# A change to a kernel

A Trainium2 kernel in raw Bass. Each change is traced through the code before it is run; then its result is given, and at the end why.

## The reference

~~~python
import numpy as np
import jax
import jax.numpy as jnp
def _softmax(x, axis=-1):
    return jax.nn.softmax(x, axis=axis)
def _gelu(x):
    return jax.nn.gelu(x, approximate=True)
def _silu(x):
    return jax.nn.silu(x)
def _sigmoid(x):
    return jax.nn.sigmoid(x)
def _layernorm(x, axis=-1, eps=1e-05):
    m = jnp.mean(x, axis=axis, keepdims=True)
    v = jnp.var(x, axis=axis, keepdims=True)
    return (x - m) / jnp.sqrt(v + eps)
def _scatter_add(tgt, idx, src, axis=0):
    return tgt.at[idx].add(src)
def _segment_sum(src, seg, n):
    return jax.ops.segment_sum(src, seg, n)
kernel_name = 'mk_adj_preln_d1_adj_r2_1dba7e'
def setup_inputs(seed: int=0):
    np.random.seed(seed)
    _w = jnp.asarray
    def _rec_inputs():
        import jax
        import jax.numpy as jnp
        _gk = jax.random.key(seed)
        x = -0.0002928 + 1 * jax.random.normal(jax.random.fold_in(_gk, 1), (4096, 256), jnp.float32)
        _a = jax.random.bernoulli(jax.random.fold_in(_gk, 2), 0.000488281, (4096, 4096))
        _a = jnp.logical_or(_a, jnp.swapaxes(_a, -1, -2))
        _a = jnp.logical_or(_a, jnp.eye(4096, dtype=bool))
        _af = _a.astype(jnp.float32)
        _af = _af * jax.random.uniform(jax.random.fold_in(_gk, 3), (4096, 4096), jnp.float32, 0.05, 1)
        adj = _af
        return (x, adj)
    x, adj = _rec_inputs()
    def _L0_gnn_setup():
        import jax, jax.numpy as jnp
        import numpy as np
        N = 4096
        DIN = 256
        DOUT = 256
        key = jax.random.key(seed)
        k1, k2, k3 = jax.random.split(key, 3)
        x = jax.random.normal(k1, (N, DIN), dtype=jnp.float32)
        adj = jax.random.uniform(k2, (N, N), dtype=jnp.float32)
        W = jax.random.normal(k3, (DIN, DOUT), dtype=jnp.float32) * (1.0 / np.sqrt(DIN))
        b = jnp.zeros((DOUT,), dtype=jnp.float32)
        return {'x': x, 'adj': adj, 'W': W, 'b': b}
    _L0_gnn_all = _L0_gnn_setup()
    _L0_gnn_in = {k: v for k, v in _L0_gnn_all.items() if k in ('W', 'b')}
    del _L0_gnn_all
    return {'x': x, 'adj': adj, 'L0_gnn_W': _L0_gnn_in['W'], 'L0_gnn_b': _L0_gnn_in['b']}
def reference(x, adj, L0_gnn_W, L0_gnn_b):
    import jax
    import jax.numpy as jnp
    def _L0_gnn_ref(x, adj, W, b):
        import jax, jax.numpy as jnp
        import numpy as np
        N = 4096
        DIN = 256
        DOUT = 256
        rowsum = adj.sum(axis=1)
        d_inv_sqrt = jnp.where(rowsum > 0, rowsum ** (-0.5), 0.0)
        normalized_adj = d_inv_sqrt[:, None] * adj * d_inv_sqrt[None, :]
        support = normalized_adj @ x
        out = support @ W + b
        return jax.nn.relu(out)
    h = jnp.maximum(_layernorm(x, axis=-1), 0.0)
    x = x + _L0_gnn_ref(h, adj, L0_gnn_W, L0_gnn_b)
    return x
_drawn_inputs = setup_inputs
def setup_inputs(seed=0):
    import zlib
    import numpy as np
    out = dict(_drawn_inputs(seed))
    spreads = {'L0_gnn_b': (0.0, 0.1)}
    factors = {}
    for name, (base, spread) in spreads.items():
        noise = np.random.default_rng([zlib.crc32(name.encode()), seed]).standard_normal(out[name].shape)
        drawn = base * np.exp(spread * noise) if base else spread * noise
        out[name] = jnp.asarray(drawn.astype(out[name].dtype))
    for name, factor in factors.items():
        out[name] = (out[name] * factor).astype(out[name].dtype)
    return out
~~~

## The kernel

This version passes the check below.

~~~python
from contextlib import ExitStack
import numpy as np
import concourse.bass as bass
from concourse import mybir
ALU = mybir.AluOpType
ACT = mybir.ActivationFunctionType
F32 = mybir.dt.float32
F32R = mybir.dt.float32r
P = 128
DMA = 16
EPS = 1e-5
TINY = float(np.finfo(np.float32).tiny)
PW = 512
BW = PW // P
SLOT = 4
WIDTHS = [2] * 14 + [4]
NP = 8
NB = 32
STEPS = len(WIDTHS)
LAST = STEPS - 1
FIRST = [sum(WIDTHS[:k]) for k in range(STEPS)]
NARROW = [w == 2 for w in WIDTHS]
RAW = 7
NC = NB // BW
EARLY = 6
HELD = 2
WARM = 20
def panel_order(k):
    return list(range(HELD, NP)) + list(range(HELD)) if k in (0, LAST) else list(range(NP))
def slot_table():
    table = []
    for k, width in enumerate(WIDTHS):
        n = SLOT // width
        order = panel_order(k)
        for q in range(NP // n):
            table.append((k, q, order[q * n:(q + 1) * n]))
    return table
SLOTS = slot_table()
BASE = [next(g for g, slot in enumerate(SLOTS) if slot[0] == k) for k in range(STEPS)]
def nat_table():
    table, m = [], EARLY
    for g in range(len(SLOTS)):
        end = min(EARLY + 2 + g + max(0, g - 20) // 8, 2 * NB)
        table.append(range(m, end))
        m = end
    return table
NATS = nat_table()
def summed_in(j):
    return next((g for g in range(len(SLOTS)) if 2 * j + 1 in NATS[g]), 0)
def scale_slots():
    table = {}
    for g, (k, q, _) in enumerate(SLOTS):
        for m in NATS[g]:
            if m % 2 and m // 2 >= RAW * BW:
                last = BASE[LAST] - 1
                table.setdefault(min(g + 2, last), []).append(m // 2)
    return table
MADE = scale_slots()
def slot_done(g):
    k, q, panels = SLOTS[g]
    return NP * k + (q + 1) * len(panels) if g >= 0 else 0
def pieces(g):
    return sum(2 if NARROW[k] else 1 for k, _, _ in SLOTS[:g + 1]) if g >= 0 else 0
def at_least(eng, sem, value):
    if value > 0:
        eng.wait_ge(sem, value)
def build(nc, x, x_t, adj, adj_t, w, b, d_dram, out):
    N, D = adj.shape[0], w.shape[0]
    FD = D // P
    HALF = N // 2
    LN = 5
    LA = 4
    RING = 3
    ROT = 2
    LX = 4
    adj_rows = adj.rearrange("(p j) (c k) -> j c p k", p=P, k=HALF)
    with ExitStack() as ctx:
        def sb(name, shape, dt=F32):
            return ctx.enter_context(nc.sbuf_tensor(name, shape, dt))
        def ps(name, shape):
            return ctx.enter_context(nc.psum_tensor(name, shape, F32))
        def sem(name):
            return ctx.enter_context(nc.semaphore(name))
        w_sb = sb("w_sb", [P, FD, D])
        b_sb = sb("b_sb", [P, FD])
        ident = sb("ident", [P, P])
        minus_half = sb("minus_half", [P, BW])
        stats = sb("stats", [P, NB, 6])
        mean2 = sb("mean2", [P, BW])
        mean_dif = sb("mean_dif", [P, BW])
        mean_dif2 = sb("mean_dif2", [P, BW])
        m2 = sb("m2", [P, BW])
        m2_eps = sb("m2_eps", [P, BW])
        var = sb("var", [P, BW])
        minus_mean = sb("minus_mean", [P, NB])
        rstd = sb("rstd", [P, NB])
        part = sb("part", [P, NB, 2])
        row_sum = sb("row_sum", [P, NB])
        row_safe = sb("row_safe", [P, NB])
        row_pos = sb("row_pos", [P, NB])
        row_pow = sb("row_pow", [P, NB])
        d = sb("d", [P, NB])
        s = sb("s", [P, NB])
        G = sb("G", [P, NB, 2, D], F32R)
        acc = sb("acc", [P, NP - HELD, FD, PW])
        nat = [sb(f"nat{e}", [P, HALF]) for e in range(LN)]
        at = [sb(f"at{e}", [P, SLOT, PW]) for e in range(LA)]
        hi = [sb(f"hi{e}", [P, SLOT, PW], F32R) for e in range(RING)]
        lo = [sb(f"lo{e}", [P, SLOT, PW], F32R) for e in range(RING)]
        turned = [sb(f"turned{e}", [P, BW * D]) for e in range(2)]
        def hT(c):
            return turned[c % 2][:, :].rearrange("p (f r) -> p f r", r=PW)
        def hW(c):
            return turned[c % 2][:, :].rearrange("p (t f) -> p t f", f=D)
        def h(c):
            if c < NP - HELD:
                flat = acc[:, c, :, :].rearrange("p f r -> p (f r)")
            else:
                e = c - (NP - HELD)
                flat = at[LA - 1][:, 2 * e:2 * e + 2, :].rearrange("p a k -> p (a k)")
            return flat.rearrange("p (t f) -> p t f", f=D)
        def d_row(i):
            n = HALF // PW
            return nat[i // n][:, i % n * PW:(i % n + 1) * PW]
        def x_out(pos):
            e = pos % LX
            flat = nat[2][:, e * BW * D:(e + 1) * BW * D] if e < 2 else turned[e - 2][:, :]
            return flat.rearrange("p (f r) -> p f r", r=PW)
        def total(pos):
            return acc[:, pos % (NP - HELD), :, :]
        held = [ps(f"held{e}", [P, FD, PW]) for e in range(HELD)]
        moved = [ps(f"moved{e}", [P, FD, PW]) for e in range(ROT)]
        x_landed = [sem(f"x_landed{e}") for e in range(NC)]
        w_landed = sem("w_landed")
        b_landed = sem("b_landed")
        nat_landed = [sem(f"nat_landed{e}") for e in range(LN)]
        at_landed = [sem(f"at_landed{e}") for e in range(LA)]
        d_saved = sem("d_saved")
        d_row_landed = [sem(f"d_row_landed{e}") for e in range(2)]
        x_out_landed = [sem(f"x_out_landed{e}") for e in range(LX)]
        consts_made = sem("consts_made")
        x_first = sem("x_first")
        mean_first = sem("mean_first")
        stats_made = sem("stats_made")
        mean_ready = sem("mean_ready")
        rstd_ready = sem("rstd_ready")
        h_ready = sem("h_ready")
        half_turned = sem("half_turned")
        half_hT_ready = sem("half_hT_ready")
        h_turned = sem("h_turned")
        hT_ready = sem("hT_ready")
        hW_done = sem("hW_done")
        hW_ready = sem("hW_ready")
        raw_hi_made = sem("raw_hi_made")
        raw_ready = sem("raw_ready")
        nat_summed = sem("nat_summed")
        s_ready = sem("s_ready")
        G_hi_made = sem("G_hi_made")
        G_ready = sem("G_ready")
        hi_ready = sem("hi_ready")
        lo_ready = sem("lo_ready")
        panel_done = sem("panel_done")
        half_done = sem("half_done")
        taken = sem("taken")
        scaled = sem("scaled")
        rectified = sem("rectified")
        out_ready = sem("out_ready")
        stored = [sem(f"stored{e}") for e in range(LX)]
        pool_step = sem("pool_step")
        uses = {}
        over = [None] * ROT
        def use(key, pair, signal, count):
            uses[key] = (pair, over[pair])
            over[pair] = (signal, count)
        for c in range(NC):
            use(("turn", c), c % ROT, hT_ready, c + 1)
        gathered = 0
        for k in range(STEPS):
            for pos, i in enumerate(panel_order(k)):
                if i >= HELD:
                    use(("panel", k, i), gathered % ROT, taken, gathered + 1)
                    gathered += 1
        def pair_of(key):
            return moved[uses[key][0]]
        def chunk_product(c):
            return held[c % HELD]
        def G_count(j):
            return j - RAW * BW + 1
        block = ctx.enter_context(nc.Block())
        @block.sync
        def _(sp):
            def load_x(c):
                sp.dma_start(h(c), x[c]).then_inc(x_landed[c], DMA)
            def save_d():
                sp.wait_ge(s_ready, NB)
                sp.dma_start(d_dram, d[:, :]).then_inc(d_saved, DMA)
            def spread_d():
                sp.wait_ge(d_saved, DMA)
                row = d_dram.rearrange("p j -> (p j)").rearrange("(o r) -> o r", o=1)
                for e in range(2):
                    half = row[:, e * HALF:(e + 1) * HALF]
                    sp.dma_start(nat[e][:, :], half.to_broadcast([P, HALF])).then_inc(d_row_landed[e], DMA)
            def load_nat(m):
                at_least(sp, nat_summed, m - LN + 1)
                sp.dma_start(nat[m % LN][:, :], adj_rows[m // 2, m % 2]).then_inc(nat_landed[m % LN], DMA)
            def load_slot(g):
                if g == LA - 1:
                    sp.wait_ge(h_turned, NC)
                at_least(sp, lo_ready, pieces(g - LA))
                sp.dma_start(at[g % LA][:, :, :], adj_t[g]).then_inc(at_landed[g % LA], DMA)
            half = BW // 2
            sp.dma_start(h(0)[:, 0:half, :], x[0][:, 0:half, :]).then_inc(x_first, DMA)
            sp.dma_start(w_sb[:, :, :], w.rearrange("(f p) n -> p f n", p=P)).then_inc(w_landed, DMA)
            sp.dma_start(h(0)[:, half:BW, :], x[0][:, half:BW, :]).then_inc(x_landed[0], DMA)
            load_x(1)
            for c in range(2, NC):
                load_x(c)
                if c < 7:
                    load_nat(c - 2)
            load_slot(0)
            load_nat(EARLY - 1)
            load_slot(1)
            sp.dma_start(b_sb[:, :], b).then_inc(b_landed, DMA)
            order = panel_order(LAST)
            for g, (k, q, _) in enumerate(SLOTS):
                if k == LAST and q == 1:
                    sp.wait_ge(nat_summed, 2 * NB)
                    sp.wait_ge(G_ready, G_count(NB - 1))
                    for pos in range(LX):
                        sp.dma_start(x_out(pos), x_t[order[pos]]).then_inc(x_out_landed[pos], DMA)
                if g == BASE[LAST]:
                    spread_d()
                for m in NATS[g]:
                    load_nat(m)
                if g == 0:
                    load_slot(2)
                if g + 3 < len(SLOTS):
                    load_slot(g + 3)
                if g == BASE[LAST] - 1:
                    save_d()
            for pos in range(NP - 1):
                sp.wait_ge(out_ready, pos + 1)
                sp.dma_start(out[order[pos]], x_out(pos)).then_inc(stored[pos % LX], DMA)
                if pos + LX < NP:
                    sp.wait_ge(stored[pos % LX], DMA * (pos // LX + 1))
                    sp.dma_start(x_out(pos), x_t[order[pos + LX]]).then_inc(x_out_landed[pos % LX], DMA)
            for f in range(FD):
                sp.wait_ge(out_ready, NP + f)
                sp.dma_start(out[order[NP - 1], :, f, :],
                             x_out(NP - 1)[:, f, :]).then_inc(stored[(NP - 1) % LX], DMA)
            for e in range(LX):
                pieces_stored = len(range(e, NP, LX)) + (FD - 1 if e == (NP - 1) % LX else 0)
                sp.wait_ge(stored[e], DMA * pieces_stored)
        @block.scalar
        def _(act):
            def sum_nat(m):
                act.wait_ge(nat_landed[m % LN], DMA * (m // LN + 1))
                nc.scalar.activation(nat[m % LN][:, :], nat[m % LN][:, :], ACT.Copy,
                                     accum_out=part[:, m // 2, m % 2:m % 2 + 1]).then_inc(nat_summed, 1)
            def round_slot(g):
                k = SLOTS[g][0]
                act.wait_ge(at_landed[g % LA], DMA * (g // LA + 1))
                at_least(act, panel_done, slot_done(g - RING))
                if not NARROW[k]:
                    nc.scalar.copy(hi[g % RING][:, :, :], at[g % LA][:, :, :]).then_inc(hi_ready, 1)
                    return
                for c in range(2):
                    j = FIRST[k] + c
                    act.wait_ge(s_ready, j + 1)
                    nc.scalar.activation(hi[g % RING][:, 2 * c:2 * c + 2, :], at[g % LA][:, 2 * c:2 * c + 2, :],
                                         ACT.Copy, scale=s[:, j:j + 1]).then_inc(hi_ready, 1)
            def take_turned(c):
                act.wait_ge(h_turned, c + 1)
                at_least(act, hW_done, c - 1)
                nc.scalar.copy(hT(c), pair_of(("turn", c))[:, :, :]).then_inc(hT_ready, 1)
            def take_first_half():
                act.wait_ge(half_turned, 1)
                columns = slice(0, PW // 2)
                nc.scalar.copy(hT(0)[:, :, columns],
                               pair_of(("turn", 0))[:, :, columns]).then_inc(half_hT_ready, 1)
            def take_second_half():
                act.wait_ge(h_turned, 1)
                columns = slice(PW // 2, PW)
                nc.scalar.copy(hT(0)[:, :, columns],
                               pair_of(("turn", 0))[:, :, columns]).then_inc(hT_ready, 1)
            def round_raw(c):
                act.wait_ge(hW_done, c + 1)
                nc.scalar.copy(G[:, BW * c:BW * (c + 1), 0, :],
                               chunk_product(c)[:, :, :].rearrange("p a (t f) -> p (a t) f", f=D)
                               ).then_inc(raw_hi_made, 1)
            def take_product(c):
                act.wait_ge(hW_done, c + 1)
                nc.scalar.copy(hW(c), chunk_product(c)[:, :, :].rearrange("p a (t f) -> p (a t) f", f=D)
                               ).then_inc(hW_ready, 1)
            def rectify(pos, f):
                act.wait_ge(scaled, FD * pos + f + 1)
                nc.scalar.activation(total(pos)[:, f, :], total(pos)[:, f, :], ACT.Relu,
                                     bias=b_sb[:, f:f + 1]).then_inc(rectified, 1)
            take_first_half()
            take_second_half()
            sum_nat(0)
            take_turned(1)
            for c in range(6):
                round_raw(c)
                take_turned(c + 2)
                if c < EARLY - 1:
                    sum_nat(c + 1)
            round_slot(0)
            round_raw(6)
            round_slot(1)
            take_product(7)
            for g, (k, q, _) in enumerate(SLOTS):
                if g + 2 < len(SLOTS):
                    round_slot(g + 2)
                for m in NATS[g]:
                    sum_nat(m)
                if k == LAST:
                    if q == 0:
                        act.wait_ge(b_landed, DMA)
                    else:
                        for f in range(FD):
                            rectify(q - 1, f)
            for f in range(FD):
                rectify(NP - 1, f)
        @block.gpsimd
        def _(pool):
            step = [0]
            def then(ins):
                step[0] += 1
                ins.then_inc(pool_step, 1)
                pool.wait_ge(pool_step, step[0])
            then(nc.gpsimd.memset(minus_half[:, :], -0.5))
            then(nc.gpsimd.memset(ident[:, :], 0.0))
            nc.gpsimd.affine_select(out=ident[:, :], in_=ident[:, :], compare_op=ALU.not_equal, fill=1.0,
                                    base=0, pattern=[[-1, P]], channel_multiplier=1).then_inc(consts_made, 1)
            def mean_of(c, first=0):
                tiles = slice(c * BW + first, (c + 1) * BW)
                pool.wait_ge(stats_made, BW * (c + 1))
                then(nc.gpsimd.tensor_tensor(out=mean2[:, first:BW], in0=stats[:, tiles, 1], in1=stats[:, tiles, 4],
                                             op=ALU.add))
                nc.gpsimd.tensor_scalar(minus_mean[:, tiles], mean2[:, first:BW], -0.5, None,
                                        ALU.mult).then_inc(mean_ready, 1)
                pool.wait_ge(mean_ready, c + 1)
            def mean_of_first():
                pool.wait_ge(stats_made, BW // 2)
                then(nc.gpsimd.tensor_tensor(out=mean2[:, 0:BW // 2], in0=stats[:, 0:BW // 2, 1],
                                             in1=stats[:, 0:BW // 2, 4], op=ALU.add))
                nc.gpsimd.tensor_scalar(minus_mean[:, 0:BW // 2], mean2[:, 0:BW // 2], -0.5, None,
                                        ALU.mult).then_inc(mean_first, 1)
            def rstd_of(c):
                tiles = slice(c * BW, (c + 1) * BW)
                then(nc.gpsimd.tensor_tensor(out=mean_dif[:, :], in0=stats[:, tiles, 1], in1=stats[:, tiles, 4],
                                             op=ALU.subtract))
                then(nc.gpsimd.tensor_tensor(out=m2[:, :], in0=stats[:, tiles, 2], in1=stats[:, tiles, 5],
                                             op=ALU.add))
                then(nc.gpsimd.tensor_tensor(out=mean_dif2[:, :], in0=mean_dif[:, :], in1=mean_dif[:, :],
                                             op=ALU.mult))
                then(nc.gpsimd.tensor_scalar(m2_eps[:, :], m2[:, :], 1.0 / D, EPS, ALU.mult, ALU.add))
                then(nc.gpsimd.tensor_scalar(mean_dif2[:, :], mean_dif2[:, :], 0.25, None, ALU.mult))
                then(nc.gpsimd.tensor_tensor(out=var[:, :], in0=mean_dif2[:, :], in1=m2_eps[:, :], op=ALU.add))
                nc.gpsimd.tensor_tensor(out=rstd[:, tiles], in0=var[:, :], in1=minus_half[:, :],
                                        op=ALU.pow).then_inc(rstd_ready, 1)
            def scale_of(j):
                one = slice(j, j + 1)
                pool.wait_ge(nat_summed, 2 * (j + 1))
                then(nc.gpsimd.tensor_tensor(out=row_sum[:, one], in0=part[:, j, 0:1], in1=part[:, j, 1:2],
                                             op=ALU.add))
                nc.gpsimd.tensor_scalar(row_pos[:, one], row_sum[:, one], 0.0, None, ALU.is_gt)
                then(nc.gpsimd.tensor_scalar(row_safe[:, one], row_sum[:, one], TINY, None, ALU.max))
                then(nc.gpsimd.tensor_tensor(out=row_pow[:, one], in0=row_safe[:, one], in1=minus_half[:, 0:1],
                                             op=ALU.pow))
                then(nc.gpsimd.tensor_tensor(out=d[:, one], in0=row_pow[:, one], in1=row_pos[:, one], op=ALU.mult))
                pool.wait_ge(rstd_ready, j // BW + 1)
                nc.gpsimd.tensor_tensor(out=s[:, one], in0=d[:, one], in1=rstd[:, one],
                                        op=ALU.mult).then_inc(s_ready, 1)
            mean_of_first()
            mean_of(0, BW // 2)
            mean_of(1)
            mean_of(2)
            mean_of(3)
            rstd_of(0)
            mean_of(4)
            scale_of(0)
            mean_of(5)
            rstd_of(1)
            mean_of(6)
            scale_of(1)
            mean_of(7)
            for j in range(2, NB):
                scale_of(j)
                if j < NC:
                    rstd_of(j)
        @block.vector
        def _(dve):
            def take_stats(c, tiles=range(BW)):
                for t in tiles:
                    if c == 0 and t == 0:
                        dve.wait_ge(x_first, DMA)
                    if t == (BW // 2 if c == 0 else 0):
                        dve.wait_ge(x_landed[c], DMA)
                    nc.vector.bn_stats(stats[:, c * BW + t, :], h(c)[:, t, :]).then_inc(stats_made, 1)
            def centre(c, tiles=range(BW)):
                for t in tiles:
                    j = BW * c + t
                    if c == 0 and t == 0:
                        dve.wait_ge(mean_first, 1)
                    if t == (BW // 2 if c == 0 else 0):
                        dve.wait_ge(mean_ready, c + 1)
                    nc.vector.tensor_scalar(h(c)[:, t, :], h(c)[:, t, :], minus_mean[:, j:j + 1], 0.0,
                                            ALU.add, ALU.max).then_inc(h_ready, 1)
            def rest_of_raw(c):
                dve.wait_ge(raw_hi_made, c + 1)
                tiles = slice(BW * c, BW * (c + 1))
                nc.vector.tensor_tensor(out=G[:, tiles, 1, :],
                                        in0=chunk_product(c)[:, :, :].rearrange("p a (t f) -> p (a t) f", f=D),
                                        in1=G[:, tiles, 0, :].bitcast(F32), op=ALU.subtract).then_inc(raw_ready, 1)
            def make_G(j):
                c = j // BW
                own = hW(c)[:, j % BW, :]
                dve.wait_ge(hW_ready, c - RAW + 1)
                dve.wait_ge(s_ready, j + 1)
                nc.vector.tensor_scalar(G[:, j, 0, :], own, s[:, j:j + 1], None, ALU.mult).then_inc(G_hi_made, 1)
                dve.wait_ge(G_hi_made, G_count(j))
                nc.vector.scalar_tensor_tensor(out=G[:, j, 1, :], in0=own, scalar=s[:, j:j + 1],
                                               in1=G[:, j, 0, :].bitcast(F32), op0=ALU.mult,
                                               op1=ALU.subtract).then_inc(G_ready, 1)
            def subtract(g, c=0):
                k = SLOTS[g][0]
                dve.wait_ge(hi_ready, pieces(g - 1) + c + 1)
                at_least(dve, panel_done, slot_done(g - RING))
                if NARROW[k]:
                    j = FIRST[k] + c
                    tiles = slice(2 * c, 2 * c + 2)
                    nc.vector.scalar_tensor_tensor(out=lo[g % RING][:, tiles, :], in0=at[g % LA][:, tiles, :],
                                                   scalar=s[:, j:j + 1], in1=hi[g % RING][:, tiles, :].bitcast(F32),
                                                   op0=ALU.mult, op1=ALU.subtract).then_inc(lo_ready, 1)
                else:
                    nc.vector.tensor_tensor(out=lo[g % RING][:, :, :], in0=at[g % LA][:, :, :],
                                            in1=hi[g % RING][:, :, :].bitcast(F32),
                                            op=ALU.subtract).then_inc(lo_ready, 1)
            def gather(k, pos):
                i = panel_order(k)[pos]
                if i < HELD:
                    return
                dve.wait_ge(panel_done, NP * k + pos + 1)
                own = acc[:, i - HELD, :, :]
                pair = pair_of(("panel", k, i))
                if k == 0:
                    nc.vector.tensor_copy(own, pair[:, :, :]).then_inc(taken, 1)
                else:
                    dve.wait_ge(taken, (NP - HELD) * (k - 1) + i - HELD + 1)
                    nc.vector.tensor_tensor(out=own, in0=pair[:, :, :], in1=own, op=ALU.add).then_inc(taken, 1)
            def scale_rows(pos):
                i = panel_order(LAST)[pos]
                dve.wait_ge(d_row_landed[i * PW // HALF], DMA)
                if i < HELD:
                    dve.wait_ge(out_ready, pos - (NP - HELD) + 1)
                    if pos < NP - 1:
                        dve.wait_ge(panel_done, NP * LAST + pos + 1)
                else:
                    dve.wait_ge(taken, (NP - HELD) * LAST + i - HELD + 1)
                for f in range(FD):
                    if pos == NP - 1:
                        dve.wait_ge(half_done, f + 1)
                    whole = held[i][:, f, :] if i < HELD else total(pos)[:, f, :]
                    nc.vector.tensor_tensor(out=total(pos)[:, f, :], in0=whole, in1=d_row(i),
                                            op=ALU.mult).then_inc(scaled, 1)
            def add_x(pos):
                dve.wait_ge(rectified, FD * (pos + 1))
                dve.wait_ge(x_out_landed[pos % LX], DMA * (pos // LX + 1))
                nc.vector.tensor_tensor(out=x_out(pos), in0=total(pos), in1=x_out(pos),
                                        op=ALU.add).then_inc(out_ready, 1)
            def add_last_x(f):
                pos = NP - 1
                dve.wait_ge(rectified, FD * pos + f + 1)
                dve.wait_ge(x_out_landed[pos % LX], DMA * (pos // LX + 1))
                nc.vector.tensor_tensor(out=x_out(pos)[:, f, :], in0=total(pos)[:, f, :], in1=x_out(pos)[:, f, :],
                                        op=ALU.add).then_inc(out_ready, 1)
            for half in (range(BW // 2), range(BW // 2, BW)):
                take_stats(0, half)
                centre(0, half)
            take_stats(1)
            centre(1)
            take_stats(2)
            centre(2)
            for c in range(3, NC):
                take_stats(c)
                rest_of_raw(c - 3)
                centre(c)
            rest_of_raw(5)
            for c in range(2):
                subtract(0, c)
            for c in range(2):
                subtract(1, c)
            for g, (k, q, panels) in enumerate(SLOTS):
                if NARROW[k] and NARROW[SLOTS[g + 2][0]]:
                    for p in range(2):
                        gather(k, 2 * q + p)
                        subtract(g + 2, p)
                elif NARROW[k]:
                    for p in range(2):
                        gather(k, 2 * q + p)
                    subtract(g + 2)
                elif g + 2 < len(SLOTS):
                    subtract(g + 2)
                if g == 0:
                    rest_of_raw(6)
                for j in MADE.get(g, ()):
                    make_G(j)
                if k == LAST:
                    if q >= 1:
                        add_x(q - 1)
                    gather(k, q)
                    scale_rows(q)
            for f in range(FD):
                add_last_x(f)
        @block.tensor
        def _(pe):
            def pair_free(key):
                if uses[key][1] is not None:
                    signal, count = uses[key][1]
                    pe.wait_ge(signal, count)
            def turn(c, tiles=range(BW)):
                key = ("turn", c)
                pair_free(key)
                for t in tiles:
                    pe.wait_ge(h_ready, BW * c + t + 1)
                    for f in range(FD):
                        mm = nc.tensor.transpose(pair_of(key)[:, f, t * P:(t + 1) * P],
                                                 h(c)[:, t, f * P:(f + 1) * P], ident[:, :])
                mm.then_inc(h_turned if tiles[-1] == BW - 1 else half_turned, 1)
            def project(c, halves=range(2)):
                half = BW // 2
                at_least(pe, raw_ready, c - 1)
                if halves[-1] == 1:
                    pe.wait_ge(hT_ready, c + 1)
                else:
                    pe.wait_ge(half_hT_ready, 1)
                for a in halves:
                    for t in range(half):
                        tile = half * a + t
                        for f in range(FD):
                            mm = nc.tensor.matmul(chunk_product(c)[:, a, t * D:(t + 1) * D],
                                                  hT(c)[:, f, tile * P:(tile + 1) * P], w_sb[:, f, :],
                                                  start=(f == 0), stop=(f == FD - 1))
                if halves[-1] == 1:
                    mm.then_inc(hW_done, 1)
            def multiply(k, pos, i, g, p):
                if i < HELD:
                    into = held[i]
                    if k == 0:
                        if i == 0:
                            pe.wait_ge(raw_ready, RAW)
                        else:
                            pe.wait_ge(hW_ready, 1)
                else:
                    into = pair_of(("panel", k, i))
                    pair_free(("panel", k, i))
                n = len(SLOTS[g][2])
                outer = [(c, f) for f in range(FD) for c in range(WIDTHS[k])] if (k, pos) == (LAST, NP - 1) else \
                    [(c, f) for c in range(WIDTHS[k]) for f in range(FD)]
                for c, f in outer:
                    j = FIRST[k] + c
                    t = c * n + p
                    if f == 0 and (c == 0 or NARROW[k]):
                        pe.wait_ge(hi_ready, pieces(g - 1) + c + 1)
                        pe.wait_ge(lo_ready, pieces(g - 1) + c + 1)
                    if f == 0 and pos == 0:
                        if j < RAW * BW:
                            pe.wait_ge(raw_ready, j // BW + 1)
                        else:
                            pe.wait_ge(G_ready, G_count(j))
                    begins = c == 0 and (i >= HELD or k == 0)
                    ends = c == WIDTHS[k] - 1 and (i >= HELD or k == LAST)
                    big, small = (G[:, j, a, f * P:(f + 1) * P] for a in range(2))
                    nc.tensor.matmul(into[:, f, :], big, hi[g % RING][:, t, :], start=begins, stop=False)
                    nc.tensor.matmul(into[:, f, :], big, lo[g % RING][:, t, :], start=False, stop=False)
                    mm = nc.tensor.matmul(into[:, f, :], small, hi[g % RING][:, t, :], start=False, stop=ends)
                    if (k, pos) == (LAST, NP - 1) and c == WIDTHS[k] - 1:
                        mm.then_inc(half_done, 1)
                if (k, pos) != (LAST, NP - 1):
                    mm.then_inc(panel_done, 1)
            pe.wait_ge(consts_made, 1)
            for _ in range(WARM):
                nc.tensor.transpose(moved[1][:, 0, 0:P], ident[:, :], ident[:, :])
            turn(0, range(BW // 2))
            pe.wait_ge(w_landed, DMA)
            project(0, range(1))
            turn(0, range(BW // 2, BW))
            project(0, range(1, 2))
            turn(1)
            for c in range(1, NC):
                if c + 1 < NC:
                    turn(c + 1)
                project(c)
            for g, (k, q, panels) in enumerate(SLOTS):
                for p, i in enumerate(panels):
                    pos = q * len(panels) + p
                    multiply(k, pos, i, g, p)
def kernel(**inputs):
    import concourse.bacc as bacc
    from concourse.bass_utils import run_bass_kernel_spmd
    x, adj, w, b = (np.asarray(inputs[name]) for name in ("x", "adj", "L0_gnn_W", "L0_gnn_b"))
    n, dim = x.shape
    blocks = adj.reshape(NP, PW, P, NB)
    slots = [blocks[panels, :, :, FIRST[k]:FIRST[k] + WIDTHS[k]].transpose(2, 3, 0, 1).reshape(P, SLOT, PW)
             for k, _, panels in SLOTS]
    arrays = {
        "in_x": np.ascontiguousarray(x.reshape(P, NP, BW, dim).transpose(1, 0, 2, 3)),
        "in_x_t": np.ascontiguousarray(x.reshape(NP, PW, dim // P, P).transpose(0, 3, 2, 1)),
        "in_adj": np.ascontiguousarray(adj),
        "in_adj_t": np.ascontiguousarray(np.stack(slots)),
        "in_w": np.ascontiguousarray(w),
        "in_b": np.ascontiguousarray(b.reshape(dim // P, P).T),
    }
    nc = bacc.Bacc("TRN2", target_bir_lowering=False, num_devices=1, dynamic_dma_scratch_size=1024)
    args = [nc.dram_tensor(name, a.shape, mybir.dt.from_np(a.dtype), kind="ExternalInput").ap()
            for name, a in arrays.items()]
    d_dram = nc.dram_tensor("d_dram", (P, NB), F32).ap()
    out = nc.dram_tensor("out", arrays["in_x_t"].shape, F32, kind="ExternalOutput").ap()
    build(nc, *args, d_dram, out)
    r = run_bass_kernel_spmd(nc, [arrays], core_ids=[0])
    return np.ascontiguousarray(np.asarray(r.results[0]["out"]).transpose(0, 3, 2, 1)).reshape(n, dim)
~~~

## The check

Each version is built for the chip and then run in the instruction-level simulator with its race detector on. The run must end, and the outputs must be finite and agree with the reference within bounds. A version can fail by a data race, a semaphore race, a deadlock, NaN or inf, wrong values, a read of memory that it has not written, or a refusal by the build. The simulator fills memory that was never written with NaN and refuses most reads of bytes that still belong to an earlier tile. The race detector takes semaphore waits and drains, with what follows from them, as order. Queue order serves between TensorE's matmuls and transposes, except in the row-tile case below; on another engine it does not order a compute instruction's write after an earlier compute instruction's read, whatever the distance. It also counts as data races, when nothing orders them, two engines on one PSUM bank and 32-partition quadrant, reads included; two matmuls from different row tiles of one tiling mode into one bank and quadrant; and two Pool instructions in which different Q7 cores both read or both write the same 16 partitions, the cores being counted from each operand's start partition. A wait on an engine's compute instruction covers its earlier compute instructions. Most reads of SBUF or PSUM bytes last written under another tensor's name are refused, padding included.

## Change 1, to the kernel above

~~~diff
--- before.py
+++ after.py
@@ -210,8 +210,8 @@
                 sp.dma_start(at[g % LA][:, :, :], adj_t[g]).then_inc(at_landed[g % LA], DMA)
             half = BW // 2
             sp.dma_start(h(0)[:, 0:half, :], x[0][:, 0:half, :]).then_inc(x_first, DMA)
+            sp.dma_start(h(0)[:, half:BW, :], x[0][:, half:BW, :]).then_inc(x_landed[0], DMA)
             sp.dma_start(w_sb[:, :, :], w.rearrange("(f p) n -> p f n", p=P)).then_inc(w_landed, DMA)
-            sp.dma_start(h(0)[:, half:BW, :], x[0][:, half:BW, :]).then_inc(x_landed[0], DMA)
             load_x(1)
             for c in range(2, NC):
                 load_x(c)
@@ -298,14 +298,16 @@
                                      bias=b_sb[:, f:f + 1]).then_inc(rectified, 1)
             take_first_half()
             take_second_half()
-            sum_nat(0)
             take_turned(1)
             for c in range(6):
                 round_raw(c)
+                if c < 2:
+                    sum_nat(c)
                 take_turned(c + 2)
-                if c < EARLY - 1:
-                    sum_nat(c + 1)
+                if 2 <= c < EARLY - 1:
+                    sum_nat(c)
             round_slot(0)
+            sum_nat(EARLY - 1)
             round_raw(6)
             round_slot(1)
             take_product(7)
@@ -380,8 +382,8 @@
             mean_of(3)
             rstd_of(0)
             mean_of(4)
+            mean_of(5)
             scale_of(0)
-            mean_of(5)
             rstd_of(1)
             mean_of(6)
             scale_of(1)
@@ -529,21 +531,20 @@
                         mm = nc.tensor.transpose(pair_of(key)[:, f, t * P:(t + 1) * P],
                                                  h(c)[:, t, f * P:(f + 1) * P], ident[:, :])
                 mm.then_inc(h_turned if tiles[-1] == BW - 1 else half_turned, 1)
-            def project(c, halves=range(2)):
+            def project(c, tiles=range(BW)):
                 half = BW // 2
-                at_least(pe, raw_ready, c - 1)
-                if halves[-1] == 1:
-                    pe.wait_ge(hT_ready, c + 1)
-                else:
-                    pe.wait_ge(half_hT_ready, 1)
-                for a in halves:
-                    for t in range(half):
-                        tile = half * a + t
-                        for f in range(FD):
-                            mm = nc.tensor.matmul(chunk_product(c)[:, a, t * D:(t + 1) * D],
-                                                  hT(c)[:, f, tile * P:(tile + 1) * P], w_sb[:, f, :],
-                                                  start=(f == 0), stop=(f == FD - 1))
-                if halves[-1] == 1:
+                if tiles[0] == 0:
+                    at_least(pe, raw_ready, c - 1)
+                for tile in tiles:
+                    if c == 0 and tile == 0:
+                        pe.wait_ge(half_hT_ready, 1)
+                    if tile == (half if c == 0 else 0):
+                        pe.wait_ge(hT_ready, c + 1)
+                    own = chunk_product(c)[:, tile // half, tile % half * D:(tile % half + 1) * D]
+                    for f in range(FD):
+                        mm = nc.tensor.matmul(own, hT(c)[:, f, tile * P:(tile + 1) * P], w_sb[:, f, :],
+                                              start=(f == 0), stop=(f == FD - 1))
+                if tiles[-1] == BW - 1:
                     mm.then_inc(hW_done, 1)
             def multiply(k, pos, i, g, p):
                 if i < HELD:
@@ -584,15 +585,14 @@
             for _ in range(WARM):
                 nc.tensor.transpose(moved[1][:, 0, 0:P], ident[:, :], ident[:, :])
             turn(0, range(BW // 2))
+            turn(0, range(BW // 2, BW))
             pe.wait_ge(w_landed, DMA)
-            project(0, range(1))
-            turn(0, range(BW // 2, BW))
-            project(0, range(1, 2))
-            turn(1)
-            for c in range(1, NC):
-                if c + 1 < NC:
-                    turn(c + 1)
-                project(c)
+            for c, n in enumerate((3, 2, 1, 0, 0, 0, 0)):
+                if n:
+                    project(c, range(n))
+                turn(c + 1)
+                project(c, range(n, BW))
+            project(NC - 1)
             for g, (k, q, panels) in enumerate(SLOTS):
                 for p, i in enumerate(panels):
                     pos = q * len(panels) + p
~~~

### Trace

1. The diff, in order:
 - SP: the load of the second half of `h(0)` (`x_landed[0]`) moves ahead of the `w_sb` load (`w_landed`).
 - ACT: `sum_nat(0)` moves behind `round_raw(0)`; sums 1 to 4 move by one place; `sum_nat(5)` now follows `round_slot(0)`. Touches `nat`, `part`, `nat_landed`, `nat_summed`.
 - Pool: `mean_of(5)` goes ahead of `scale_of(0)`. Touches `mean2`, `minus_mean`, `mean_ready`.
 - PE `project`: takes tile ranges; `raw_ready` is awaited only if `tiles[0] == 0`, and the `half_hT_ready` and `hT_ready` waits sit at given tiles. Touches `held`, `hT`.
 - PE main: both halves of `turn(0)` run back to back, then `w_landed`, then projects split 3, 2, 1, 0, 0, 0, 0 around `turn(c + 1)`. Touches `moved`, `held`.

2. SP hunk. Each DMA has its own semaphore: `x_first`, `x_landed[0]`, `w_landed`. The two h(0) pieces cover tiles 0-1 and 2-3, which are disjoint. DVE waits `x_landed[0]` at t = 2, and PE waits `w_landed` before the first project. No count changes.

3. ACT sums. The old order was sum 0, then in the loop sums 1..5 for c = 0..4. The new order is c=0: 0, c=1: 1, c=2: 2, c=3: 3, c=4: 4, then 5 after `round_slot(0)`. All six run once, in ascending order, so `nat_summed >= m - LN + 1` keeps its meaning. Does `round_slot(0)` starve? It waits `s_ready` 1 and 2; `scale_of(1)` waits `nat_summed >= 4`, and five sums are issued before it. SP's `load_nat(5)` waits for 1 and is reached after `load_slot(0)`, so `sum_nat(5)` has its data. Nothing circular here.

4. Pool. `mean_of(5)` waits `stats_made >= 24`. DVE reaches `take_stats(5)` after `centre(4)` (`mean_ready >= 5`, given by `mean_of(4)`) and `rest_of_raw(1)` (`raw_hi_made >= 2`). ACT's `round_raw(1)` follows `sum_nat(0)` and `take_turned(2)`, neither of which needs `s`. `mean2` is rewritten after `mean_ready` of the previous call was awaited. `scale_of(0)` then needs `nat_summed >= 2`, given at c=1, and `mean_of(6)` follows. `mean_of(7)` comes behind `scale_of(1)`, which needs sums 0..3; ACT issues sum 3 at c=3, and `take_turned(7)`, which needs chunk 7 centred, is only at c=5. At c=4 `take_turned(6)` needs `mean_of(6)`, which needs sums 0 and 1 only. The order closes.

5. `project` counts. c=0: range(3) then range(3,4); the last one ends at tile 3 and gives `hW_done` 1. c=1: range(2), `turn(2)`, range(2,4) gives 2. c=2: range(1), `turn(3)`, range(1,4) gives 3. c=3..6: `turn(c+1)`, then the whole chunk. `project(7)` gives 8. Tiles: tile 3 goes to `[:, 1, 256:512]`, the same address as the old a=1, t=1. Each tile has f=0 with start and f=1 with stop, adjacent, so a later start in that bank clears bits only of completed tiles, which the Trainium skill's page "PSUM — Partial Sum Buffer" describes as bits, not data.

6. Waits in `project`. At c=0, tile 0 waits `half_hT_ready >= 1` and tile 2 waits `hT_ready >= 1`. At c=1, tile 0 waits `hT_ready >= 2`; `turn(1)` was issued before it and `take_turned(1)` precedes `round_raw(0)` on ACT. At c=2, `raw_ready >= 1` is awaited ahead of `turn(3)`: DVE runs `rest_of_raw(0)` after `take_stats(3)` and before `centre(3)`, needing `raw_hi_made` 1, which needs `hW_done` 1. `hT_ready >= 3` comes from `take_turned(2)`, whose `turn(2)` is already issued. PE does not wait on something behind itself.

7. `turn(c)` pair reuse. `turn(1)` uses `moved[1]`, free. `turn(2)` uses `moved[0]` and waits `hT_ready >= 1`, which ACT gives from `take_second_half`; a wait on an engine's compute instruction covers its earlier compute instructions, so the first-half copy is covered too. `turn(3)` waits 2. Whole-pair reuse closes.

8. The two halves of `turn(0)`. `moved[0]` is [128, 2, 512] fp32: f=0 and f=1 are one 2 KiB bank each. The first half writes columns 0..255 of both banks and gives `half_turned`. ACT's `take_first_half` waits `half_turned >= 1` and reads `pair_of(("turn", 0))[:, :, 0:256]`, all 128 partitions of both banks. The second half writes columns 256..511 of the same two banks. Is that write ordered after the ACT read?

9. The old PE stream had `project(0, range(1))` between the halves, with `pe.wait_ge(half_hT_ready, 1)`, an increment on that very ACT copy. The new stream goes straight on. What remains is `pair_free(("turn", 0))`, whose `uses` entry is `(0, None)`, so no wait; and `h_ready >= 3` then `>= 4`. `h_ready` comes from DVE `centre(0, half 2)`, which waits `mean_ready >= 1`. That needs Pool's `mean_of(0, 2)`, on `stats_made >= 4`, which comes from `take_stats` after `x_landed[0]`. This chain holds DVE, Pool and SP only; no ACT increment is in it.

10. The opposite order is missing too: `take_first_half` waits only for `half_turned`, not `h_turned`. So the ACT read of columns 0..255 and PE's transposes into columns 256..511 are unordered on bank f=0 and on bank f=1, in all four quadrants. The Trainium skill's page on PSUM states that disjoint columns of one bank and quadrant still collide between ScalarE reads and TensorE writes. The check counts this as a data race. Bytes being disjoint does not save it.

11. Remaining places: `take_second_half` waits `h_turned >= 1`, after all four tiles. `held[0]` is first read by ACT after `hW_done` 1, and the next PE write there (`project(2)`, tile 0) waits `raw_ready >= 1`, DVE's last read. `held[1]` is alike with `raw_ready >= 2` at c=3. The split range(1,4) at c=2 skips `raw_ready` but its tile 0 part has already waited on PE. These hold.

12. Forecast: no deadlock or count fault was found, and values would be right but for the collision. The fault is on an early instruction pair and depends on a wait that was removed, so a detector that goes by waits should report ACT's first-half copy against the second half of `turn(0)` on `moved[0]` before anything else.

Verdict before the run: it fails with a data race (chance of passing: 4 in 100).

### Result

The version failed with a data race.

~~~text
PsumBankConflict: PSUM bank conflict (core 0): Activation READ(moved0) and the earlier PE WRITE(moved0) both use PSUM bank 4, partitions 0-31, and nothing orders them: the earlier instruction is PE instruction #25 and engine Activation is only synchronized with PE instructions through #24.
Prior Instruction I-2281 :  PE Matmult wait:S[h_ready]>=3 out=[dt.float32@moved0_set+256:[[1024, 128], [1, 128]]] in=[dt.float32@ident_set:[[128, 128], [1, 128]], dt.float32@acc_set+512:[[6144, 128], [1, 128]]] start_tensor_calc=True stop_tensor_calc=True is_transpose=True tile_size=(128, 128) tile_position=(0, 0) 
Current Instruction I-355 : ACT TensorCopy wait:S[half_turned]>=1 out=[dt.float32@turned0_set:[[1024, 128], [512, 2], [1, 256]]] in=[dt.float32@moved0_set:[[1024, 128], [512, 2], [1, 256]]]  update:S[half_hT_ready]++1
~~~

## Trying a fix

Steps 8 to 10 found it. PE #25, `moved0_set+256` behind `h_ready` 3, opens the second half of `turn(0)`; ACT's copy on `half_turned` knows PE only through #24. PE must await `half_hT_ready` between the halves, which keeps them together ahead of `w_landed`.

~~~diff
--- before.py
+++ after.py
@@ -586,4 +586,5 @@
                 nc.tensor.transpose(moved[1][:, 0, 0:P], ident[:, :], ident[:, :])
             turn(0, range(BW // 2))
+            pe.wait_ge(half_hT_ready, 1)
             turn(0, range(BW // 2, BW))
             pe.wait_ge(w_landed, DMA)
~~~

The added wait puts every second-half transpose after ACT's read of both banks of `moved[0]`. It cannot deadlock: that copy needs only `half_turned`, raised by the first half already issued. No count changes, and the later wait in `project` stays true. `take_second_half` waits `h_turned`, and `turn(2)` waits `hT_ready`. The remaining risk is a second fault hidden in the Pool, sum or split-project reordering; recounting their waits found none. Chance of passing: 94 in 100.

The patched version passed the check.

The run confirms that one PE wait removes the reported conflict, and the check found no second fault behind it; the patched version was not run on a chip. The patch cures the fault and keeps every hunk, with both halves of `turn(0)` ahead of `w_landed`. It gives up the overlap of the second half's transposes with ACT's first copy. Making `take_first_half` wait for `h_turned` would be another place, untried.

## Why change 1 failed

The rule that decides it stands in the check and on the Trainium skill's PSUM page: two engines collide per bank and quadrant, disjoint columns included. Before the change, the `half_hT_ready` wait in `project(0, range(1))`, which stood between the halves, held PE back.

On a chip an overlap in time would raise `PSUM_COLLISION` and mostly spoil the read, by the PSUM page. How often it overlaps is not run.

The trace in hindsight. The forecast was right. Steps 8 to 10 decided it, and step 12 named the pair that the message prints.

The message names one bank; step 10 adds bank f=1 by the same code. The patched version keeps the Pool order, the ACT sums and the 3, 2, 1 splits, and passes, so none of those hunks fails the check once the wait is added.

To carry over. When PE work is reordered, list the waits inside each block moved out from between two PSUM writes, and check whether one of them held back a write into a bank and 32-partition quadrant that another engine may still be reading or writing, even at other columns.
